# A change to a kernel

A Trainium2 kernel in raw Bass. Each change is traced through the code before it is run; then its result is given, and at the end why.

## The inputs

The reference program's inputs, by name, type and shape:

~~~text
x: float32 [50000, 64]
src: int32 [50000]
dst: int32 [50000]
edge_type_16: int32 [50000]
L0_gnn_weight: float32 [16, 64, 64]
L1_gnn_weight: float32 [8, 64, 64]
L1_gnn_w_comp: float32 [16, 8]
L1_gnn_h_bias: float32 [64]
L1_gnn_loop_weight: float32 [64, 64]
~~~

## The kernel

This version passes the check below. Parts that the changes do not touch are left out, as marked.

~~~python
from contextlib import ExitStack
import numpy as np
import concourse.bass as bass
from concourse import mybir
P = 128
D = 64
T = 4
RING = 4
A, B = 4, 4
WIN = 4
WINDOWS = ((0, 2), (40, 3), (80, WIN))
CUTS = tuple(n // RING for n, _ in WINDOWS[1:])
NG = 8
EPS = 1e-5
ALU = mybir.AluOpType
ACT = mybir.ActivationFunctionType
AX = mybir.AxisListType
F32 = mybir.dt.float32
BF16 = mybir.dt.bfloat16
I32 = mybir.dt.int32
I16 = mybir.dt.int16
U8 = mybir.dt.uint8
def padded_tiles(n):
    return -(-n // (P * NG)) * NG
class Step:
    def __init__(self, turn, u, total, past=0, least=None):
        self.fixed = isinstance(turn, int)
        self.turn, self.u, self.total, self.past = turn + u // RING, u % RING, total, past
        self.least = (turn if self.fixed else least) + u // RING
    def back(self, lag):
        return Step(self.turn, self.u - lag, self.total, self.past, self.least)
    @property
    def live(self):
        return not self.fixed or 0 <= RING * self.turn + self.u < self.total
    @property
    def n(self):
        return self.turn * RING + self.u
    def had(self, n):
        return not self.fixed or RING * self.turn + self.u >= n
    def count(self, each=1, ago=0):
        return (self.turn * RING + self.past * self.total + (self.u + 1 - ago)) * each
    def uses(self, each, ago=0):
        per_pass = (self.total - self.u + RING - 1) // RING
        return (self.turn + self.past * per_pass + (1 - ago)) * each
def window(s):
    n = RING * s.least + s.u
    return next(w for first, w in reversed(WINDOWS) if n >= first)
def pipeline(eng, total, lags, step, past=0, head=1, cuts=()):
    end = total // RING
    written = -(-lags // RING)
    for s in range(RING * head):
        step(Step(s // RING, s % RING, total, past))
    first = head
    for cut in (*cuts, end):
        if cut > first:
            with eng.Fori(first, cut) as turn:
                for u in range(RING):
                    step(Step(turn, u, total, past, first))
        if cut < end:
            for n in range(RING * cut, RING * (cut + written)):
                step(Step(n // RING, n % RING, total, past))
        first = cut + written
    for s in range(RING * end, total + lags):
        step(Step(s // RING, s % RING, total, past))
def two_layer_rgcn(nc, x, src_cols, dst_rows, dst_cols, type_rows, type_cols, W0, V1, comp1, bias1, loop1, out):
    N = x.shape[0]
    R = W0.shape[0]
    NB = V1.shape[0]
    NT = padded_tiles(N)
    NF = N // P
    NR = N - NF * P
    ET = dst_cols.shape[1]
    QUADS = ET // T
    GROUPS = NT // NG
    TPP = dst_rows.shape[1] // P
    EP = type_rows.shape[1]
    WC = WIN * D
    LAST = (NT - 1) * D
    assert R == A * B and A == 4 and ET % T == 0 and D * 2 == P
    assert QUADS * T == NT and NF // T == QUADS - 1 and NF % T and NR
    with ExitStack() as ctx:
        def sb(name, shape, dt=F32):
            return ctx.enter_context(nc.sbuf_tensor(name, shape, dt))
        def psum(name, shape):
            return ctx.enter_context(nc.psum_tensor(name, shape, F32))
        def sem(name):
            return ctx.enter_context(nc.semaphore(name))
        mask_dram = nc.dram_tensor("mask_dram", [A, ET * P], BF16).ap()
        span_dram = nc.dram_tensor("span_dram", [2, ET], I32).ap()
        x1_dram = nc.dram_tensor("x1_dram", [P, NT * D], F32).ap()
        h1_dram = nc.dram_tensor("h1_dram", [P * NT, D], F32).ap()
# ... lines 92 to 134 left out
        sums = sb("sums", [P, RING, NG])
        mean = sb("mean", [P, RING, NG])
        spread = sb("spread", [P, RING, NG])
        std = sb("std", [P, RING, NG])
        rstd = sb("rstd", [P, RING, NG])
# ... lines 140 to 149 left out
        hot = sb("hot", [P, 2, T, WIN * P], BF16)
        dense = sb("dense", [P, RING, NG * D])
        shown = sb("shown", [P, RING, NG * D])
        square_of_x1 = rows[:].rearrange("p (i r) t d -> p i (r t d)", i=2)
        hT_sb = masked[:].rearrange("p i q e -> p (i q) e")
        ps_t = [psum(f"ps_t{i}", [P, T * P]) for i in range(2)]
        ps_y = [psum(f"ps_y{i}", [P, T, B, D]) for i in range(2)]
        ps_w = [psum(f"ps_w{i}", [P, 2, WC]) for i in range(2)]
# ... lines 158 to 169 left out
        class Layer:
            def __init__(s, n):
# ... lines 172 to 180 left out
                s.shift_done = sem(f"shift_done{n}")
                s.twice_done = sem(f"twice_done{n}")
                s.turned = sem(f"turned{n}")
                s.masked_done = sem(f"masked_done{n}")
# ... lines 185 to 196 left out
                s.x_tail = sem(f"x_tail{n}")
                s.x_added = sem(f"x_added{n}")
                s.turn_lag = (2, 1)[n]
                s.prod_lag = s.turn_lag + 1
                s.pick_lag = s.turn_lag + 2
                s.win_lag = s.turn_lag + 3
                s.add_lag = s.turn_lag + 4
                s.head = 2
        layers = [Layer(0), Layer(1)]
        held = {name: sem(f"held_{name}") for name in ("pool", "sp", "dve")}
        x1_done = sem("x1_done")
        m_sum = sem("m_sum")
        m_mean = sem("m_mean")
        m_square = sem("m_square")
        m_spread = sem("m_spread")
        m_std = sem("m_std")
        m_rstd = sem("m_rstd")
        m_cent = sem("m_cent")
        m_h = sem("m_h")
        m_x1_out = [sem(f"m_x1_out{i}") for i in range(RING)]
        m_h_out = [sem(f"m_h_out{i}") for i in range(RING)]
        m_turned = sem("m_turned")
        m_hT = sem("m_hT")
        m_loop = sem("m_loop")
        m_acc = sem("m_acc")
        f_x1_in = [sem(f"f_x1_in{i}") for i in range(RING)]
        f_bias = sem("f_bias")
        f_sum = sem("f_sum")
        f_out = [sem(f"f_out{i}") for i in range(RING)]
        quads_by_window = [n for n, _ in WINDOWS] + [QUADS]
        edge_tiles_by_window = [(T * n, T * quads_by_window[i + 1], w) for i, (n, w) in enumerate(WINDOWS)]
        acc_tiles = acc[:].rearrange("p (t d) -> p t d", d=D)
        HT_LAG, ACC_LAG = 4, 6
        X_LAG = 4
        HALF_ACC = NT // 2 * D
        def dense_tiles(s):
            return dense[:, s.u].rearrange("p (t d) -> p t d", d=D)
        def loops(s):
            return ps_y[s.u % 2][:, 0:2].rearrange("n t b o -> n (t b o)").rearrange("n (j m) -> n j m", m=2 * D)
        def load_passes(eng, kind):
            return nc.values_load(passes[0:1, 0:1], engines=[kind], min_val=1, max_val=-(-NT // WINDOWS[0][1]),
                                  skip_runtime_bounds_check_because="a span of node tiles over WIN")
        def high(words):
            return words.bitcast(BF16).rearrange("... (d two) -> ... d two", two=2)[..., 1]
        def group_dram(table, n):
            return table[bass.ds(n * (NG * P), NG * P), :].rearrange("(t p) d -> p t d", p=P)
        def pass_start(eng, L, k):
            eng.wait_ge(L.start, k + 1)
        block = ctx.enter_context(nc.Block())
        @block.sync
        def _(sp):
            sp.dma_start(drow[:], dst_rows.rearrange("q (t e) -> q t e", e=P)).then_inc(edges_in, 16)
            sp.dma_start(type_r[:], type_rows).then_inc(edges_in, 16)
            sp.dma_start(dst_i[:], dst_cols).then_inc(edges_in, 16)
            sp.dma_start(type_c[:], type_cols).then_inc(edges_in, 16)
            sp.dma_start(src_i[:], src_cols).then_inc(src_in, 16)
            sp.wait_ge(c_dve, 4)
            sp.dma_start(span_dram.rearrange("h (q t) -> q h t", t=TPP), lohi[:]).then_inc(span_out, 16)
            sp.wait_ge(span_out, 16)
            sp.dma_start(span[0:1], span_dram.unsqueeze(0)).then_inc(span_in, 16)
            sp.dma_start(low_i[:], span_dram[0].unsqueeze(0).broadcast_to([P, ET])).then_inc(span_in, 16)
            sp.wait_ge(c_dve, 9)
            sp.dma_start(mask_dram.rearrange("a (q e) -> q a e", e=EP), mask_r[:]).then_inc(mask_out, 16)
            sp.wait_ge(mask_out, 16)
            def x_load(L, s):
                if not s.fixed or s.n < NF // T:
                    sp.dma_start(x_part[:, s.u],
                                 x[bass.ds(s.n * (T * P), T * P), :].rearrange("(t p) d -> p t d", p=P)).then_inc(L.x_in[s.u], 16)
                else:
                    sp.dma_start(x_part[:, s.u, 0:NF % T],
                                 x[s.n * T * P:NF * P, :].rearrange("(t p) d -> p t d", p=P)).then_inc(L.x_in[s.u], 16)
                    sp.dma_start(x_part[0:NR, s.u, NF % T], x[NF * P:N, :]).then_inc(L.x_tail, 16)
            def edge_loads(L, layer, index):
                passes_r = load_passes(sp, mybir.EngineType.SP)
                def step(s):
                    if s.live:
                        if s.had(RING):
                            sp.wait_ge(L.rows_in[s.u], s.uses(16 * T, ago=1))
                            sp.sem_inc(held["sp"], 1)
                        sp.dma_start(idx[:, s.u], index[:, bass.ds(s.n * T, T)]).then_inc(L.idx_in[s.u], 16)
                    m = s.back(L.turn_lag)
                    if m.live:
                        if m.had(RING):
                            sp.wait_ge(L.masked_done, m.count(ago=RING))
                            sp.sem_inc(held["sp"], 1)
                        for p in range(2):
                            for a2 in range(2):
                                sp.dma_start(
                                    mask[a2 * D:a2 * D + D, m.u, p],
                                    mask_dram[2 * p + a2, bass.ds(m.n * (T * P), T * P)].unsqueeze(0)
                                    .broadcast_to([D, T * P])).then_inc(L.mask_in[m.u], 16)
                    if layer == 0 and m.live:
                        if m.had(RING):
                            sp.wait_ge(L.x_added, m.count(ago=RING))
                            sp.sem_inc(held["sp"], 1)
                        x_load(L, m)
                    c = s.back(L.turn_lag + 1)
                    if c.live:
                        if c.had(RING):
                            sp.wait_ge(L.chosen, c.count(each=B - 1, ago=RING))
                            sp.sem_inc(held["sp"], 1)
                        sp.dma_start(sel[:, c.u], is_b[:, bass.ds(c.n * T, T)]).then_inc(L.sel_in[c.u], 16)
                with sp.Fori(0, passes_r) as k:
                    pass_start(sp, L, k)
                    pipeline(sp, QUADS, L.turn_lag + 1, step, k, head=L.head)
            sp.wait_ge(ready, 1)
            sp.wait_ge(src_in, 16)
            edge_loads(layers[0], 0, src_i)
            def mid(s):
                b = s.back(3)
                if b.live:
                    if b.fixed and b.n == 0:
                        sp.wait_ge(x1_done, 1)
                    columns = bass.ds(b.n * (NG * D), NG * D)
                    if b.had(RING):
                        sp.wait_ge(m_acc, b.count(ago=RING))
                        sp.sem_inc(held["sp"], 1)
                    sp.dma_start(x1_dram[:, columns], acc[:, columns]).then_inc(m_x1_out[b.u], 16)
                    sp.wait_ge(m_h, b.count())
                    sp.sem_inc(held["sp"], 1)
                    sp.dma_start(h1_columns[:, columns], shown[:, b.u]).then_inc(m_h_out[b.u], 16)
            h1_columns = h1_dram.rearrange("(p t) d -> p (t d)", p=P)
            pipeline(sp, GROUPS, 3, mid, head=2)
            edge_loads(layers[1], 1, src_h)
            for u in range(RING):
                sp.wait_ge(m_x1_out[u], 16 * ((GROUPS - u + RING - 1) // RING))
                sp.wait_ge(m_h_out[u], 16 * ((GROUPS - u + RING - 1) // RING))
            def last(s):
                if s.live:
                    if s.had(RING):
                        sp.wait_ge(f_out[s.u], s.uses(16, ago=1))
                        sp.sem_inc(held["sp"], 1)
                    sp.dma_start(dense[:, s.u], x1_dram[:, bass.ds(s.n * (NG * D), NG * D)]).then_inc(f_x1_in[s.u], 16)
                w = s.back(2)
                if w.live:
                    sp.wait_ge(f_sum, w.count())
                    sp.sem_inc(held["sp"], 1)
                    whole = not w.fixed or (w.n + 1) * NG <= NF
                    tiles = dense[:, w.u].rearrange("p (t d) -> p t d", d=D)
                    if whole:
                        sp.dma_start(group_dram(out, w.n), tiles).then_inc(f_out[w.u], 16)
                    else:
                        t0 = NF - w.n * NG
                        if t0:
                            sp.dma_start(out[w.n * NG * P:NF * P, :].rearrange("(t p) d -> p t d", p=P),
                                         tiles[:, 0:t0]).then_inc(f_out[w.u], 16)
                        if NR:
                            sp.dma_start(out[NF * P:N, :], tiles[0:NR, t0]).then_inc(f_out[w.u], 16)
            pipeline(sp, GROUPS, 2, last)
            ends = [16 * ((GROUPS - u + RING - 1) // RING) for u in range(RING)]
            ends[(GROUPS - 1) % RING] += 16 * ((NF > (GROUPS - 1) * NG) + (NR > 0) - 1)
            for u in range(RING):
                sp.wait_ge(f_out[u], ends[u])
        @block.gpsimd
        def _(pool):
            nc.gpsimd.memset(loopw[:], 0.0).then_inc(made, 1)
            nc.gpsimd.memset(zero[:], 0.0).then_inc(zero_made, 1)
            nc.gpsimd.iota(iota_i[:], pattern=[[1, WIN * P]], base=0, channel_multiplier=0).then_inc(made, 1)
            nc.gpsimd.iota(row_i[:], pattern=[[0, 1]], base=0, channel_multiplier=1).then_inc(made, 1)
            nc.gpsimd.memset(eps[:], EPS).then_inc(made, 1)
            nc.gpsimd.memset(one[:], 1.0).then_inc(made, 1)
            nc.gpsimd.memset(first_pass[:], 1.0).then_inc(made, 1)
            nc.gpsimd.memset(acc[:, 0:HALF_ACC], 0.0).then_inc(acc_zero, 1)
            def gathers(L, layer, table):
                passes_r = load_passes(pool, mybir.EngineType.Pool)
                def gather(s):
                    if not s.live:
                        return
                    pool.wait_ge(L.idx_in[s.u], s.uses(16))
                    if s.had(RING):
                        pool.wait_ge(L.twice_done, s.count(ago=RING))
                    pool.sem_inc(held["pool"], 1)
                    for t in range(T):
                        nc.gpsimd.indirect_dma_start(
                            out=rows[:, s.u, t], out_offset=None, in_=table,
                            in_offset=bass.IndirectOffsetOnAxis(ap=idx[:, s.u, t:t + 1], axis=0),
                        ).then_inc(L.rows_in[s.u], 16)
                with pool.Fori(0, passes_r) as k:
                    pass_start(pool, L, k)
                    pipeline(pool, QUADS, 0, gather, k, head=2)
            pool.wait_ge(ready, 1)
            gathers(layers[0], 0, x)
            def mid(s):
                if s.had(RING):
                    pool.wait_ge(m_h, s.count(ago=RING))
                pool.wait_ge(m_mean, s.count())
                nc.gpsimd.tensor_tensor(dense_tiles(s), acc_tiles[:, bass.ds(s.n * NG, NG)],
                                        mean[:, s.u].unsqueeze(2).broadcast_to([P, NG, D]),
                                        ALU.subtract).then_inc(m_cent, 1)
            pipeline(pool, GROUPS, 0, mid)
            for u in range(RING):
                pool.wait_ge(m_h_out[u], 16 * ((GROUPS - u + RING - 1) // RING))
            gathers(layers[1], 1, h1_dram)
        @block.tensor
        def _(pe):
            def edge_products(L, weights, layer):
                passes_r = load_passes(pe, mybir.EngineType.PE)
                def turn_rows(s):
                    pe.wait_ge(L.twice_done, s.count())
                    if s.had(2):
                        pe.wait_ge(L.masked_done, s.count(ago=2))
                    for t in range(T):
                        mm = pe.transpose(ps_t[s.u % 2][:, t * P:t * P + P],
                                          twice[:, s.u % 2, t].rearrange("e a d -> e (a d)"), ident[:])
                    mm.then_inc(L.turned, 1)
                def products(s):
                    pe.wait_ge(L.masked_done, s.count())
                    if s.had(2):
                        pe.wait_ge(L.chosen, s.count(each=B - 1, ago=2))
                    for t in range(T):
                        for p in range(2):
                            mm = pe.matmul(ps_y[s.u % 2][:, t].rearrange("e b o -> e (b o)"),
                                           masked[:, s.u % 2, p, t * P:t * P + P],
                                           weights(p), start=(p == 0), stop=(p == 1))
                    mm.then_inc(L.prod_done, 1)
                def windows(s):
                    pe.wait_ge(L.hot_done, s.count())
                    pe.wait_ge(L.low_done, s.count())
                    for h in range(2):
                        if s.had(1):
                            pe.wait_ge(L.added, s.count(each=T, ago=1) - (2 - 2 * h))
                        for j in range(2):
                            t = 2 * h + j
                            parts = high(msg[:, s.u % 2, t]), high(rest[:, s.u % 2, t]), low[:, s.u % 2, t]
                            for w in range(window(s)):
                                for n, part in enumerate(parts):
                                    mm = pe.matmul(ps_w[h][:, j, w * D:w * D + D],
                                                   hot[:, s.u % 2, t, w * P:w * P + P],
                                                   part, start=(n == 0), stop=(n == 2))
                        mm.then_inc(L.win_done, 1)
                def step(s):
                    turned, made_, won = s.back(L.turn_lag), s.back(L.prod_lag), s.back(L.win_lag)
                    if turned.live:
                        turn_rows(turned)
                    if made_.live:
                        products(made_)
                    if won.live:
                        windows(won)
                with pe.Fori(0, passes_r) as k:
                    pass_start(pe, L, k)
                    pipeline(pe, QUADS, L.win_lag, step, k, head=L.head, cuts=CUTS)
            pe.wait_ge(ready, 1)
            pe.wait_ge(w0_in, 16 * 4)
            edge_products(layers[0], lambda p: w0[:, p].rearrange("k b o -> k (b o)"), 0)
            pe.wait_ge(const_in, 16 * 9)
            def mid(s):
                t = s.back(3)
                if t.live:
                    pe.wait_ge(m_h, t.count())
                    if t.had(2):
                        pe.wait_ge(m_hT, t.count(ago=2))
                    for j in range(NG // 2):
                        mm = pe.transpose(ps_t[t.u % 2][:, j * P:j * P + P], shown[:, t.u, j * P:j * P + P], ident[:])
                    mm.then_inc(m_turned, 1)
                b = s.back(4)
                if b.live:
                    pe.wait_ge(m_hT, b.count())
                    if b.had(2):
                        pe.wait_ge(m_acc, b.count(ago=2))
                    for j in range(NG // 2):
                        mm = pe.matmul(loops(b)[:, j], hT_sb[:, b.u, j * P:j * P + P],
                                       loopw[:].rearrange("k a o -> k (a o)"), start=True, stop=True)
                    mm.then_inc(m_loop, 1)
            pipeline(pe, GROUPS, 4, mid, head=2)
            edge_products(layers[1], lambda p: w1[:, p * B:p * B + B].rearrange("k b o -> k (b o)"), 1)
        @block.scalar
        def _(act):
# ... lines 464 to 470 left out
            for a2 in range(2):
                half_p = slice(a2 * D, a2 * D + D)
                for p in range(2):
                    act.dma_start(comp[half_p, p * B:p * B + B],
                                  comp_split[a2, p].unsqueeze(0).broadcast_to([D, B, NB])).then_inc(const_in, 16)
                act.dma_start(v1[half_p], v_split).then_inc(const_in, 16)
                act.dma_start(loopw[half_p, a2], loop1).then_inc(const_in, 16)
            act.dma_start(bias[:], bias1.unsqueeze(0).broadcast_to([P, D])).then_inc(const_in, 16)
            act.wait_ge(zero_made, 1)
            rest_acc = acc[:, HALF_ACC:]
            act.activation(rest_acc, zero[:, 0:1].broadcast_to([P, rest_acc.shape[1]]), ACT.Copy).then_inc(acc_zero, 1)
            act.wait_ge(ready, 1)
            def edge_scalars(L, layer):
                passes_r = load_passes(act, mybir.EngineType.Activation)
                def total_rows(s):
                    act.wait_ge(L.rows_in[s.u], s.uses(16 * T))
                    for t in range(T):
                        a = act.activation(scratch[:, 0, t], rows[:, s.u, t], ACT.Copy,
                                           accum_out=total[:, s.u % 2, t:t + 1])
                    a.then_inc(L.total_done, 1)
                def negate(s):
                    act.wait_ge(L.total_done, s.count())
                    if s.had(2):
                        act.wait_ge(L.shift_done, s.count(ago=2))
                    act.activation(negm[:, s.u % 2], total[:, s.u % 2], ACT.Copy,
                                   scale=-1.0 / D).then_inc(L.negm_done, 1)
                def square(s):
                    act.wait_ge(L.negm_done, s.count())
                    for t in range(T):
                        a = act.activation(scratch[:, 1, t], rows[:, s.u, t], ACT.Square, bias=negm[:, s.u % 2, t:t + 1],
                                           accum_out=squares[:, s.u % 2, t:t + 1])
                    a.then_inc(L.squares_done, 1)
                def deviation(s):
                    act.wait_ge(L.squares_done, s.count())
                    if s.had(2):
                        act.wait_ge(L.rstd_done, s.count(ago=2))
                    act.activation(std[:, s.u % 2, 0:T], squares[:, s.u % 2], ACT.Sqrt,
                                   scale=1.0 / D, bias=eps[:]).then_inc(L.std_done, 1)
                def normalize(s):
                    act.wait_ge(L.shift_done, s.count())
                    if s.had(2):
                        act.wait_ge(L.turned, s.count(ago=2))
                    for t in range(T):
                        a = act.activation(twice[:, s.u % 2, t], rows[:, s.u, t].unsqueeze(1).broadcast_to([P, 2, D]), ACT.Relu,
                                           scale=rstd[:, s.u % 2, t:t + 1], bias=shift[:, s.u % 2, t:t + 1])
                    a.then_inc(L.twice_done, 1)
                def double(s):
                    act.wait_ge(L.rows_in[s.u], s.uses(16 * T))
                    if s.had(2):
                        act.wait_ge(L.turned, s.count(ago=2))
                    act.activation(twice[:, s.u % 2], rows[:, s.u].unsqueeze(2).broadcast_to([P, T, 2, D]),
                                   ACT.Copy).then_inc(L.twice_done, 1)
                def far(s):
                    if s.had(2):
                        act.wait_ge(L.win_done, s.count(each=2, ago=2))
                    nodes = window(s) * P
                    for t in range(T):
                        a = act.activation(hot[:, s.u % 2, t, 0:nodes], iota[:, 0:nodes], ACT.Abs,
                                           bias=rel[:, bass.ds(s.n * T + t, 1)])
                    a.then_inc(L.far_done, 1)
                def one_hot(s):
                    act.wait_ge(L.far_done, s.count())
                    tiles = hot[:, s.u % 2, :, 0:window(s) * P]
                    act.activation(tiles, tiles, ACT.Relu, scale=-1.0, bias=one[:]).then_inc(L.hot_done, 1)
                def first(s):
                    act.wait_ge(L.prod_done, s.count())
                    if s.had(2):
                        act.wait_ge(L.win_done, s.count(each=2, ago=2))
                    act.activation(msg[:, s.u % 2], ps_y[s.u % 2][:, :, 0], ACT.Copy).then_inc(L.first_done, 1)
                def step(s):
                    if s.back(L.pick_lag).live:
                        first(s.back(L.pick_lag))
                        if layer == 1:
                            far(s.back(L.pick_lag))
                            one_hot(s.back(L.pick_lag))
                    if layer == 1 and s.live:
                        double(s)
                    if layer == 0 and s.live:
                        total_rows(s)
                        negate(s)
                    if layer == 0 and s.back(1).live:
                        normalize(s.back(1))
                    if layer == 0 and s.live:
                        square(s)
                        deviation(s)
                with act.Fori(0, passes_r) as k:
                    pass_start(act, L, k)
                    pipeline(act, QUADS, L.pick_lag, step, k, head=L.head, cuts=CUTS)
            edge_scalars(layers[0], 0)
            def mid(s):
                q = s.back(1)
                if q.live:
                    act.wait_ge(m_cent, q.count())
                    if q.had(2):
                        act.wait_ge(m_spread, q.count(ago=2))
                    act.activation(square_of_x1[:, q.u % 2], dense[:, q.u], ACT.Square).then_inc(m_square, 1)
                c = s.back(HT_LAG)
                if c.live:
                    if c.had(RING):
                        act.wait_ge(m_loop, c.count(ago=RING))
                    act.wait_ge(m_turned, c.count())
                    act.activation(hT_sb[:, c.u], ps_t[c.u % 2][:], ACT.Copy).then_inc(m_hT, 1)
                e = s.back(ACC_LAG)
                if e.live:
                    act.wait_ge(m_loop, e.count())
                    act.wait_ge(m_x1_out[e.u], e.uses(16))
                    act.activation(acc[:, bass.ds(e.n * (NG * D), NG * D)],
                                   loops(e).rearrange("n j m -> n (j m)"), ACT.Copy).then_inc(m_acc, 1)
                b = s.back(2)
                if b.live:
                    act.wait_ge(m_spread, b.count())
                    if b.had(RING):
                        act.wait_ge(m_rstd, b.count(ago=RING))
                    act.activation(std[:, b.u], spread[:, b.u], ACT.Sqrt, scale=1.0 / D, bias=eps[:]).then_inc(m_std, 1)
            pipeline(act, GROUPS, ACC_LAG, mid, head=3)
            edge_scalars(layers[1], 1)
        @block.vector
        def _(dve):
            steps = [0]
            def done(ins):
                steps[0] += 1
                ins.then_inc(c_dve, 1)
                dve.wait_ge(c_dve, steps[0])
            dve.wait_ge(edges_in, 16 * 4)
            dve.wait_ge(src_in, 16)
            done(dve.tensor_reduce(lohi[:, 0], drow[:], AX.X, ALU.min))
            done(dve.tensor_scalar(lohi[:, 0], lohi[:, 0], P.bit_length() - 1, None, ALU.arith_shift_right))
            done(dve.tensor_reduce(lohi[:, 1], drow[:], AX.X, ALU.max))
            done(dve.tensor_scalar(lohi[:, 1], lohi[:, 1], P.bit_length() - 1, None, ALU.arith_shift_right))
            done(dve.tensor_scalar(type_a[:], type_r[:], B.bit_length() - 1, None, ALU.arith_shift_right))
            for a in range(A):
                done(dve.tensor_scalar(mask_r[:, a], type_a[:], float(a), None, ALU.is_equal))
            done(dve.tensor_scalar(type_b[:], type_c[:], B - 1, None, ALU.bitwise_and))
            for b in range(B):
                done(dve.tensor_scalar(is_b[:, :, b], type_b[:], float(b), None, ALU.is_equal))
            dve.wait_ge(made, 6)
            done(dve.tensor_copy(iota[:], iota_i[:]))
            done(dve.tensor_copy(row[:], row_i[:]))
            done(dve.tensor_scalar(ident[:], iota[:, 0:P], row[:, 0:1], None, ALU.is_equal))
            dve.wait_ge(span_in, 32)
            done(dve.tensor_tensor(wide[0:1], span[0:1, 1], span[0:1, 0], ALU.subtract))
            for e0, e1, w in edge_tiles_by_window:
                part = wide[0:1, e0:e1]
                by, bits = {2: (1, 1), 3: (171, 9), 4: (1, 2)}[w]
                assert all(by * n >> bits == n // w for n in range(NT))
                done(dve.tensor_scalar(part, part, by, None, ALU.mult))
                done(dve.tensor_scalar(part, part, bits, None, ALU.arith_shift_right))
            done(dve.tensor_reduce(widest[0:1], wide[0:1], AX.X, ALU.max))
            done(dve.tensor_scalar(passes[0:1], widest[0:1], 1, None, ALU.add))
            dve.nop().then_inc(layers[0].start, 1)
            dve.nop().then_inc(ready, 1)
            def edge_sums(L, layer):
                passes_r = load_passes(dve, mybir.EngineType.DVE)
                def invert(s):
                    i = s.u % 2
                    dve.wait_ge(L.std_done, s.count())
                    if s.had(2):
                        dve.wait_ge(L.twice_done, s.count(ago=2))
                    dve.reciprocal(rstd[:, i, 0:T], std[:, i, 0:T]).then_inc(L.rstd_done, 1)
                def offset(s):
                    i = s.u % 2
                    dve.wait_ge(L.rstd_done, s.count())
                    dve.wait_ge(L.negm_done, s.count())
                    dve.tensor_tensor(shift[:, i], negm[:, i], rstd[:, i, 0:T], ALU.mult).then_inc(L.shift_done, 1)
                def mask_rows(s, p):
                    i = s.u % 2
                    if p == 0:
                        dve.wait_ge(L.turned, s.count())
                        dve.wait_ge(L.mask_in[s.u], s.uses(16 * 4))
                        if s.had(2):
                            dve.wait_ge(L.prod_done, s.count(ago=2))
                    m = dve.tensor_tensor(masked[:, i, p], ps_t[i][:], mask[:, s.u, p], ALU.mult)
                    if p:
                        m.then_inc(L.masked_done, 1)
                def choose(s, b):
                    i = s.u % 2
                    if b == 1:
                        dve.wait_ge(L.first_done, s.count())
                        dve.wait_ge(L.sel_in[s.u], s.uses(16))
                        dve.sem_inc(held["dve"], 1)
                    elif layer == 1:
                        dve.wait_ge(L.chosen, s.count(each=B - 1) - (B - b))
                        dve.sem_inc(held["dve"], 1)
                    dve.copy_predicated(msg[:, i], sel[:, s.u, :, b:b + 1].broadcast_to([P, T, D]),
                                        ps_y[i][:, :, b]).then_inc(L.chosen, 1)
                def split_rest(s):
                    i = s.u % 2
                    dve.wait_ge(L.chosen, s.count(each=B - 1))
                    dve.tensor_tensor(rest[:, i], msg[:, i], high(msg[:, i]), ALU.subtract).then_inc(L.rest_done, 1)
                def split_low(s):
                    i = s.u % 2
                    dve.wait_ge(L.rest_done, s.count())
                    dve.tensor_tensor(low[:, i], rest[:, i], high(rest[:, i]), ALU.subtract).then_inc(L.low_done, 1)
                def one_hot(s, t):
                    i = s.u % 2
                    if t == 0 and s.had(2):
                        dve.wait_ge(L.win_done, s.count(each=2, ago=2))
                    if t % 2:
                        dve.wait_ge(L.chosen, s.count(each=B - 1) - (1 - t // 2) - 1)
                    nodes = window(s) * P
                    h = dve.tensor_scalar(hot[:, i, t, 0:nodes], iota[:, 0:nodes], rel[:, bass.ds(s.n * T + t, 1)],
                                          None, ALU.is_equal)
                    if t == T - 1:
                        h.then_inc(L.hot_done, 1)
                def add_x(s):
                    dve.wait_ge(L.x_in[s.u], s.uses(16))
                    if s.fixed and s.n == NF // T:
                        dve.wait_ge(L.x_tail, (s.past + 1) * 16)
                    before = s.back(X_LAG)
                    if before.live:
                        dve.wait_ge(L.added, before.count(each=T))
                    if s.had(1):
                        dve.wait_ge(L.x_added, s.count(ago=1))
                    to = acc[:, bass.ds(s.n * (T * D), T * D)]
                    dve.scalar_tensor_tensor(to, x_part[:, s.u].rearrange("p t d -> p (t d)"), first_pass[:, 0:1],
                                             to, ALU.mult, ALU.add).then_inc(L.x_added, 1)
                def add_window(s, t, at):
                    if t % 2 == 0:
                        dve.wait_ge(L.win_done, s.count(each=2) - (1 - t // 2))
                    before = s.back(1 - X_LAG)
                    if layer == 0 and t == 0 and before.live:
                        dve.wait_ge(L.x_added, before.count())
                    if s.had(1) or t > 0:
                        dve.wait_ge(L.added, s.count(each=T) - (T - t))
                    columns = window(s) * D
                    to = acc[:, bass.ds(at, columns)]
                    dve.tensor_tensor(to, ps_w[t // 2][:, t % 2, 0:columns], to, ALU.add).then_inc(L.added, 1)
                def step(s):
                    turned, x_of, picked, won = (
# ... lines 700 to 708 left out
                    if lw:
                        at = nc.values_load_multi_w_load_instructions(
                            off[:, bass.ds(won.n, 1)].rearrange("p q t -> p (q t)"), engines=[mybir.EngineType.DVE],
                            min_val=0, max_val=LAST,
                            skip_runtime_bounds_check_because="the windows are held to acc where they are set")[1]
# ... lines 714 to 740 left out
                with dve.Fori(0, passes_r) as k:
                    pipeline(dve, QUADS, L.add_lag - 1, step, k, head=L.head, cuts=CUTS)
                    dve.wait_ge(L.added, (k + 1) * (QUADS * T))
                    if layer == 0:
                        dve.wait_ge(L.x_added, (k + 1) * QUADS)
                        dve.memset(first_pass[:], 0.0).then_inc(L.moved, 1)
                    for e0, e1, w in edge_tiles_by_window:
                        by = float(w * P) if layer else float(-w * P)
                        dve.tensor_scalar(rel[:, e0:e1], rel[:, e0:e1], by, None, ALU.add).then_inc(L.moved, 1)
                        part = off[:, e0 // T:e1 // T]
                        dve.tensor_scalar(part, part, w * D, LAST, ALU.add, ALU.min).then_inc(L.moved, 1)
                    dve.wait_ge(L.moved, (k + 1) * (2 * len(WINDOWS) + (layer == 0)))
                    dve.nop().then_inc(L.start, 1)
            done(dve.tensor_copy(low_f[:], low_i[:]))
            done(dve.tensor_copy(rel[:], dst_i[:]))
            done(dve.scalar_tensor_tensor(rel0[:], low_f[:], float(-P), rel[:], ALU.mult, ALU.add))
            by_quad = span[0:1, 0].rearrange("p (q t) -> p q t", t=T)
            done(dve.tensor_scalar(off0[:], by_quad, D, None, ALU.mult))
            done(dve.tensor_copy(rel[:], rel0[:]))
            done(dve.tensor_copy(off[:], off0[:]))
            done(dve.tensor_scalar(wide[:], src_i[:], P - 1, None, ALU.bitwise_and))
            done(dve.tensor_scalar(wide[:], wide[:], NT, None, ALU.mult))
            done(dve.tensor_scalar(src_h[:], src_i[:], P.bit_length() - 1, None, ALU.arith_shift_right))
            done(dve.tensor_tensor(src_h[:], src_h[:], wide[:], ALU.add))
            dve.wait_ge(const_in, 16 * 9)
            for c in range(NB):
                to = w1 if c == 0 else wt
                done(dve.tensor_tensor(to[:], v1[:, c].unsqueeze(1).broadcast_to([P, 2 * B, D]),
                                       comp[:, :, c:c + 1].broadcast_to([P, 2 * B, D]), ALU.mult))
                if c:
                    done(dve.tensor_tensor(w1[:], w1[:], wt[:], ALU.add))
            dve.wait_ge(acc_zero, 2)
            edge_sums(layers[0], 0)
            dve.nop().then_inc(x1_done, 1)
            def mid(s):
                m, q, h = s.back(1), s.back(3), s.back(4)
                if m.live:
                    dve.wait_ge(m_sum, m.count())
                    if m.had(RING):
                        dve.wait_ge(m_cent, m.count(ago=RING))
                    dve.tensor_scalar(mean[:, m.u], sums[:, m.u], 1.0 / D, None, ALU.mult).then_inc(m_mean, 1)
                if s.live:
                    if s.had(RING):
                        dve.wait_ge(m_mean, s.count(ago=RING))
                    dve.tensor_reduce(sums[:, s.u], acc_tiles[:, bass.ds(s.n * NG, NG)], AX.X, ALU.add).then_inc(m_sum, 1)
                if h.live:
                    dve.wait_ge(m_std, h.count())
                    if h.had(RING):
                        dve.wait_ge(m_h, h.count(ago=RING))
                    dve.reciprocal(rstd[:, h.u], std[:, h.u]).then_inc(m_rstd, 1)
                    dve.wait_ge(m_rstd, h.count())
                    if h.had(RING):
                        dve.wait_ge(m_h_out[h.u], h.uses(16, ago=1))
                        dve.wait_ge(m_turned, h.count(ago=RING))
                    dve.scalar_tensor_tensor(shown[:, h.u].rearrange("p (t d) -> p t d", d=D), dense_tiles(h), 0.0,
                                             rstd[:, h.u].unsqueeze(2).broadcast_to([P, NG, D]),
                                             ALU.max, ALU.mult).then_inc(m_h, 1)
                if q.live:
                    dve.wait_ge(m_square, q.count())
                    if q.had(RING):
                        dve.wait_ge(m_std, q.count(ago=RING))
                    dve.tensor_reduce(spread[:, q.u], square_of_x1[:, q.u % 2].rearrange("p (t d) -> p t d", d=D),
                                      AX.X, ALU.add).then_inc(m_spread, 1)
            pipeline(dve, GROUPS, 4, mid, head=2)
            done(dve.tensor_scalar(rel[:], rel0[:], -1.0, None, ALU.mult))
            done(dve.tensor_copy(off[:], off0[:]))
            dve.nop().then_inc(layers[1].start, 1)
            dve.wait_ge(m_acc, GROUPS)
            edge_sums(layers[1], 1)
            def last(s):
                if s.live:
                    part = acc_tiles[:, bass.ds(s.n * NG, NG)]
                    dve.tensor_tensor(part, part, bias[:].unsqueeze(1).broadcast_to([P, NG, D]),
                                      ALU.add).then_inc(f_bias, 1)
                b = s.back(1)
                if b.live:
                    dve.wait_ge(f_bias, b.count())
                    dve.wait_ge(f_x1_in[b.u], b.uses(16))
                    tiles = dense[:, b.u]
                    dve.scalar_tensor_tensor(tiles, acc[:, bass.ds(b.n * (NG * D), NG * D)], 0.0, tiles,
                                             ALU.max, ALU.add).then_inc(f_sum, 1)
            pipeline(dve, GROUPS, 1, last)
_OUTS = [((50000, 64), "float32")]
def kernel(x, src, dst, edge_type_16, L0_gnn_weight, L1_gnn_weight, L1_gnn_w_comp, L1_gnn_h_bias, L1_gnn_loop_weight):
# ... lines 825 to 828 left out
    n, e, rels = x.shape[0], src.shape[0], np.asarray(L0_gnn_weight).shape[0]
    tiles = padded_tiles(e)
    filled = [np.concatenate([v, np.full(tiles * P - e, c, np.int32)])
              for v, c in ((src, 0), (dst, n - 1), (kind, rels))]
    cols = [np.ascontiguousarray(v.reshape(tiles, P).T) for v in filled]
    arrays = {
        "x": x, "src_cols": cols[0], "dst_rows": filled[1].reshape(-1, T * P), "dst_cols": cols[1],
# ... lines 836 to 841 left out
    args = [nc.dram_tensor(k, v.shape, mybir.dt.from_np(v.dtype), kind="ExternalInput").ap() for k, v in arrays.items()]
    args += [nc.dram_tensor(f"out_{i}", s, mybir.dt.from_np(np.dtype(d)), kind="ExternalOutput").ap()
             for i, (s, d) in enumerate(_OUTS)]
    two_layer_rgcn(nc, *args)
    r = run_bass_kernel_spmd(nc, [arrays], core_ids=[0])
    return r.results[0]["out_0"]
~~~

## The check

Each version is built for the chip and then run in the instruction-level simulator with its race detector on. The run must end, and the outputs must be finite and agree with the reference within bounds. A version can fail by a data race, a semaphore race, a deadlock, NaN or inf, wrong values, a read of memory that it has not written, or a refusal by the build. The simulator fills memory that was never written with NaN and refuses most reads of bytes that still belong to an earlier tile. The race detector takes semaphore waits and drains, with what follows from them, as order. Queue order serves between TensorE's matmuls and transposes, except in the row-tile case below; on another engine it does not order a compute instruction's write after an earlier compute instruction's read, whatever the distance. It also counts as data races, when nothing orders them, two engines on one PSUM bank and 32-partition quadrant, reads included; two matmuls from different row tiles of one tiling mode into one bank and quadrant; and two Pool instructions in which different Q7 cores both read or both write the same 16 partitions, the cores being counted from each operand's start partition. A wait on an engine's compute instruction covers its earlier compute instructions. Most reads of SBUF or PSUM bytes last written under another tensor's name are refused, padding included.

## Change 1, to the kernel above

~~~diff
--- before.py
+++ after.py
@@ -212,7 +212,7 @@
         m_std = sem("m_std")
         m_rstd = sem("m_rstd")
         m_cent = sem("m_cent")
-        m_h = sem("m_h")
+        m_h = [sem(f"m_h{i}") for i in range(2)]
         m_x1_out = [sem(f"m_x1_out{i}") for i in range(RING)]
         m_h_out = [sem(f"m_h_out{i}") for i in range(RING)]
         m_turned = sem("m_turned")
@@ -231,6 +231,8 @@
         HALF_ACC = NT // 2 * D
         def dense_tiles(s):
             return dense[:, s.u].rearrange("p (t d) -> p t d", d=D)
+        def halves(s):
+            return s.turn * (RING // 2) + (s.u // 2 + 1)
         def loops(s):
             return ps_y[s.u % 2][:, 0:2].rearrange("n t b o -> n (t b o)").rearrange("n (j m) -> n j m", m=2 * D)
         def load_passes(eng, kind):
@@ -312,7 +314,7 @@
                         sp.wait_ge(m_acc, b.count(ago=RING))
                         sp.sem_inc(held["sp"], 1)
                     sp.dma_start(x1_dram[:, columns], acc[:, columns]).then_inc(m_x1_out[b.u], 16)
-                    sp.wait_ge(m_h, b.count())
+                    sp.wait_ge(m_h[b.u % 2], halves(b))
                     sp.sem_inc(held["sp"], 1)
                     sp.dma_start(h1_columns[:, columns], shown[:, b.u]).then_inc(m_h_out[b.u], 16)
             h1_columns = h1_dram.rearrange("(p t) d -> p (t d)", p=P)
@@ -376,14 +378,28 @@
                     pipeline(pool, QUADS, 0, gather, k, head=2)
             pool.wait_ge(ready, 1)
             gathers(layers[0], 0, x)
-            def mid(s):
-                if s.had(RING):
-                    pool.wait_ge(m_h, s.count(ago=RING))
-                pool.wait_ge(m_mean, s.count())
-                nc.gpsimd.tensor_tensor(dense_tiles(s), acc_tiles[:, bass.ds(s.n * NG, NG)],
-                                        mean[:, s.u].unsqueeze(2).broadcast_to([P, NG, D]),
-                                        ALU.subtract).then_inc(m_cent, 1)
-            pipeline(pool, GROUPS, 0, mid)
+            def mid(n):
+                if n < GROUPS:
+                    if n >= RING:
+                        pool.wait_ge(m_h[n % 2], (n - RING) // 2 + 1)
+                    pool.wait_ge(m_mean, n + 1)
+                    tiles = dense[:, n % RING].rearrange("p (t d) -> p t d", d=D)
+                    nc.gpsimd.tensor_tensor(tiles, acc_tiles[:, n * NG:(n + 1) * NG],
+                                            mean[:, n % RING].unsqueeze(2).broadcast_to([P, NG, D]),
+                                            ALU.subtract).then_inc(m_cent, 1)
+                h = n - 3
+                if h >= 0 and h % 2:
+                    r = h % RING
+                    pool.wait_ge(m_rstd, h + 1)
+                    if h >= RING:
+                        pool.wait_ge(m_h_out[r], 16 * (h // RING))
+                        pool.wait_ge(m_turned, h - RING + 1)
+                    tiles = dense[:, r].rearrange("p (t d) -> p t d", d=D)
+                    nc.gpsimd.tensor_tensor(shown[:, r].rearrange("p (t d) -> p t d", d=D), tiles,
+                                            rstd[:, r].unsqueeze(2).broadcast_to([P, NG, D]),
+                                            ALU.mult).then_inc(m_h[1], 1)
+            for n in range(GROUPS + 3):
+                mid(n)
             for u in range(RING):
                 pool.wait_ge(m_h_out[u], 16 * ((GROUPS - u + RING - 1) // RING))
             gathers(layers[1], 1, h1_dram)
@@ -442,7 +458,7 @@
             def mid(s):
                 t = s.back(3)
                 if t.live:
-                    pe.wait_ge(m_h, t.count())
+                    pe.wait_ge(m_h[t.u % 2], halves(t))
                     if t.had(2):
                         pe.wait_ge(m_hT, t.count(ago=2))
                     for j in range(NG // 2):
@@ -519,7 +535,7 @@
                     if s.had(2):
                         act.wait_ge(L.turned, s.count(ago=2))
                     act.activation(twice[:, s.u % 2], rows[:, s.u].unsqueeze(2).broadcast_to([P, T, 2, D]),
-                                   ACT.Copy).then_inc(L.twice_done, 1)
+                                   ACT.Relu).then_inc(L.twice_done, 1)
                 def far(s):
                     if s.had(2):
                         act.wait_ge(L.win_done, s.count(each=2, ago=2))
@@ -569,7 +585,7 @@
                     if c.had(RING):
                         act.wait_ge(m_loop, c.count(ago=RING))
                     act.wait_ge(m_turned, c.count())
-                    act.activation(hT_sb[:, c.u], ps_t[c.u % 2][:], ACT.Copy).then_inc(m_hT, 1)
+                    act.activation(hT_sb[:, c.u], ps_t[c.u % 2][:], ACT.Relu).then_inc(m_hT, 1)
                 e = s.back(ACC_LAG)
                 if e.live:
                     act.wait_ge(m_loop, e.count())
@@ -773,12 +789,13 @@
             edge_sums(layers[0], 0)
             dve.nop().then_inc(x1_done, 1)
             def mid(s):
-                m, q, h = s.back(1), s.back(3), s.back(4)
-                if m.live:
-                    dve.wait_ge(m_sum, m.count())
-                    if m.had(RING):
-                        dve.wait_ge(m_cent, m.count(ago=RING))
-                    dve.tensor_scalar(mean[:, m.u], sums[:, m.u], 1.0 / D, None, ALU.mult).then_inc(m_mean, 1)
+                q, h = s.back(3), s.back(4)
+                if q.live:
+                    dve.wait_ge(m_square, q.count())
+                    if q.had(RING):
+                        dve.wait_ge(m_std, q.count(ago=RING))
+                    dve.tensor_reduce(spread[:, q.u], square_of_x1[:, q.u % 2].rearrange("p (t d) -> p t d", d=D),
+                                      AX.X, ALU.add).then_inc(m_spread, 1)
                 if s.live:
                     if s.had(RING):
                         dve.wait_ge(m_mean, s.count(ago=RING))
@@ -786,21 +803,20 @@
                 if h.live:
                     dve.wait_ge(m_std, h.count())
                     if h.had(RING):
-                        dve.wait_ge(m_h, h.count(ago=RING))
+                        dve.wait_ge(m_h[h.u % 2], halves(h.back(RING)))
                     dve.reciprocal(rstd[:, h.u], std[:, h.u]).then_inc(m_rstd, 1)
+                if s.live:
+                    if s.had(RING):
+                        dve.wait_ge(m_cent, s.count(ago=RING))
+                    dve.wait_ge(m_sum, s.count())
+                    dve.tensor_scalar(mean[:, s.u], sums[:, s.u], 1.0 / D, None, ALU.mult).then_inc(m_mean, 1)
+                if h.live and h.u % 2 == 0:
                     dve.wait_ge(m_rstd, h.count())
                     if h.had(RING):
                         dve.wait_ge(m_h_out[h.u], h.uses(16, ago=1))
                         dve.wait_ge(m_turned, h.count(ago=RING))
-                    dve.scalar_tensor_tensor(shown[:, h.u].rearrange("p (t d) -> p t d", d=D), dense_tiles(h), 0.0,
-                                             rstd[:, h.u].unsqueeze(2).broadcast_to([P, NG, D]),
-                                             ALU.max, ALU.mult).then_inc(m_h, 1)
-                if q.live:
-                    dve.wait_ge(m_square, q.count())
-                    if q.had(RING):
-                        dve.wait_ge(m_std, q.count(ago=RING))
-                    dve.tensor_reduce(spread[:, q.u], square_of_x1[:, q.u % 2].rearrange("p (t d) -> p t d", d=D),
-                                      AX.X, ALU.add).then_inc(m_spread, 1)
+                    dve.tensor_tensor(shown[:, h.u].rearrange("p (t d) -> p t d", d=D), dense_tiles(h),
+                                      rstd[:, h.u].unsqueeze(2).broadcast_to([P, NG, D]), ALU.mult).then_inc(m_h[0], 1)
             pipeline(dve, GROUPS, 4, mid, head=2)
             done(dve.tensor_scalar(rel[:], rel0[:], -1.0, None, ALU.mult))
             done(dve.tensor_copy(off[:], off0[:]))
~~~

### Trace

1. Hunks in order.
 - `m_h` becomes two semaphores, `m_h0` and `m_h1`.
 - `halves(s)` is added: `s.turn * 2 + (s.u // 2 + 1)`.
 - SP `mid` waits on `m_h[b.u % 2]`.
 - Pool `mid` becomes a Python loop over n = 0..51. It keeps the centring into `dense` and gains `shown` for odd h = n-3, with waits on `m_rstd`, `m_h_out` and `m_turned`, and increments `m_h[1]`.
 - PE `mid` waits on `m_h[t.u % 2]`.
 - ACT `double` and the copy into `hT_sb` change from Copy to Relu.
 - DVE `mid` reorders to spread(s-3), sums(s), rstd(s-4), mean(s), shown(s-4). The last runs for even groups only, is now a plain product, and increments `m_h[0]`.

2. Sizes. N = 50000 gives NF = 390, NR = 80, NT = 49*8 = 392, GROUPS = 49. DVE runs fixed steps 0..7, `Fori` turns 2..11 (steps 8..47), then 48..52.

3. Does `halves` count correctly? Group n is the (n//2+1)-th of its parity. With n = 4*turn+u this is 2*turn + u//2 + 1: n=0 gives 1, n=1 gives 1, n=7 gives 4, n=48 gives 25. `h.back(RING)` has u-4, so `u // RING` = -1: the turn drops by one and u is kept. For h=9 it gives group 5, count 3, which is right. Pool's `(n - RING) // 2 + 1` gives 1 at n=4 and 23 at n=48 (group 44). These agree.

4. Are all groups produced? Pool reaches odd h from n=4 (h=1) to n=50 (h=47), 24 groups. DVE makes even h 0..48, 25 groups, the last at step 52. In the `Fori`, h.u has the parity of h and is a Python number, so the `if` resolves at build time. Each `m_h` half has one incrementing engine, so different engines' increments cannot meet one wait.

5. Values. The old result was max(cent,0)*rstd; now `shown` = cent*rstd, with rstd positive because `eps` is inside the Sqrt. Who reads it? The PE transpose into `ps_t`, followed by `hT_sb` with `ACT.Relu`; Relu is elementwise and commutes with a transpose. The other reader is the DMA into `h1_dram`, gathered into `rows` in layer 1. There only `double` reads `rows` (`if layer == 1 and s.live: double(s)`); `total_rows`, `square` and `normalize` are gated on layer 0. `double` now applies Relu. Both paths get exactly one Relu, and `last` takes its residual from `x1_dram`, untouched.

6. Pool reads `dense` slot h%4 that Pool itself wrote at step h. The Trainium skill's GPSIMD page warns that consecutive Pool instructions are no barrier, so is there a wait? `pool.wait_ge(m_rstd, h + 1)`: rstd(h) waited on `m_std`, Sqrt(h) on `m_spread`, spread(h) on `m_square`, and Square(h) on `m_cent` h+1. The write is thus complete before the read, and the same wait orders rstd. All operands start at partition 0, so each core stays on its own 16 partitions.

7. Overwriting `dense`: cent(n) replaces group n-4. Its readers were ACT Square(n-4) and shown(n-4). `pool.wait_ge(m_h[n % 2], ...)` covers shown(n-4), whose producer had already passed `m_rstd`, hence `m_square`. For n=5, Pool waits for its own shown(1) through `m_h[1] >= 1`. This holds for both parities.

8. Overwriting `shown`: slots 0 and 2 are DVE's, 1 and 3 Pool's. Pool h=5: `m_h_out[1] >= 16*(5//4)` = 16 and `m_turned >= 2`, that is, groups 0 and 1 transposed. Both prior readers are done. At h=47 it is 16*11, the eleven uses of slot 3 through group 43, and `m_turned >= 44`. The next DMA on `m_h_out[r]` is issued only after `m_h[1]` of h, which follows this wait, so no later increments mix in. DVE keeps the original lines for even h.

9. Overwriting `rstd`: rstd(h) waits on `m_h[h.u % 2]` for group h-4, whichever engine read it. `mean(s)` waits on `m_cent` for s-4 and on `m_sum` for s. `sums(s)` waits on `m_mean` for s-4, which covers DVE's own earlier read. `spread(q)` still waits on `m_std`, and `std` still waits on `m_rstd`.

10. Early writes into buffers that layer 0 used: `rstd` and `std`. Sqrt(0) waits on `m_spread` 1, a DVE increment later than DVE's layer-0 reads. rstd(0) waits on `m_std` 1, after ACT's layer-0 `normalize`. The moved mean touches only `sums` and `mean`.

11. Deadlock? Pool at even n blocks on rstd(n-3), DVE step n+1, before cent(n+1). On DVE step n+1, the items before rstd are spread(n-2), needing cent(n-2), already issued; and sums(n+1), needing only `m_mean` of n-3. mean(n+1) comes after rstd and needs cent(n-3). rstd(n-3) needs Sqrt(n-3) from ACT step n-1, which needs spread(n-3) from DVE step n.
 That ACT step also needs cent(n-2), transpose(n-5) and loop(n-7). Transpose(n-5) needs shown(n-5), an odd group, from Pool step n-2. No edge returns to Pool step n.

12. First trip by hand, n=4: Pool needs shown(0) for cent(4). DVE step 4 does spread(1), sums(4), rstd(0), mean(4) with `m_cent >= 1`, shown(0). Then cent(4) runs, and DVE step 5 reaches rstd(1) for Pool's h=1. Middle, n=20: h=17 needs DVE step 21; its spread(18) needs cent(18), past. Last, n=50: rstd(47) at DVE step 51, whose spread(48) needs cent(48), issued at n=48. All three advance.

13. SP: group b waits on `m_acc` for b-4, made at ACT step b+2. Shown groups needed up to there ask for `m_h_out` of groups at most b-5, already issued. No cycle closes through SP either.

14. PE and later phases. ACT's overwrite of `acc` columns e waits on `m_loop`, behind transpose(e), behind `m_h` of e, behind cent(e), so Pool's read is ordered. Pool's gathers wait for all `m_h_out`, hence every `m_h`, so every spread has read `square_of_x1` before `rows` is refilled. DVE's `m_acc, GROUPS` orders `hT_sb` before `masked`. SP waited for both halves of `m_h` before it reloads `dense` in `last`.

15. Legality. Pool's operands are SBUF tensors in the same form as its subtraction, so the skill's ban on GpSimd in PSUM is not touched. ACT may read PSUM in the Relu. Relu is already used in the kernel, and `ACT.Square` without bias already builds. One semaphore is added and no memory. The omitted declarations are unchanged by the diff.

16. Forecast: the riskiest new access is Pool's read of `dense` and write of `shown` for odd groups. The `m_rstd`, `m_h_out` and `m_turned` waits close it, and `m_h[1]` guards reuse of `dense` and `rstd`. The new cross-engine wait is acyclic because DVE emits rstd before mean. No fault was found, and a pass is expected.

Verdict before the run: it passes the check (chance of passing: 91 in 100).

### Result

The version passed the check. It also gave the right result on a Trainium2 chip.

## Why change 1 passed

A near version deadlocked:

~~~text
DeadlockException: Deadlock detected!
simulate(): machine quiescent with 32 timeline(s) still parked — deadlock:
  core 0 I-13428: parked on SemWait { wait: SyncWait { sync_type: semaphore, id: 204, ant_name: Some("m_std"), wait_mode: sem_ge_imm, wait_value: Some(4), wait_reg: None }, receive_overhead_ns: 7 }
  core 0 I-1401: parked on SemWait { wait: SyncWait { sync_type: semaphore, id: 208, ant_name: Some("m_h1"), wait_mode: sem_ge_imm, wait_value: Some(1), wait_reg: None }, receive_overhead_ns: 8 }
[cut]
~~~

From that version to this one:

~~~diff
--- before.py
+++ after.py
@@ -388,5 +388,5 @@
                                             mean[:, n % RING].unsqueeze(2).broadcast_to([P, NG, D]),
                                             ALU.subtract).then_inc(m_cent, 1)
-                h = n - 4
+                h = n - 3
                 if h >= 0 and h % 2:
                     r = h % RING
@@ -399,5 +399,5 @@
                                             rstd[:, r].unsqueeze(2).broadcast_to([P, NG, D]),
                                             ALU.mult).then_inc(m_h[1], 1)
-            for n in range(GROUPS + 4):
+            for n in range(GROUPS + 3):
                 mid(n)
             for u in range(RING):
~~~

The easiest place to break is Pool waiting for its own product. Before `dense` slot 1 is rewritten, the centring for n=5 waits on `m_h[n % 2]` for `(5 - 4) // 2 + 1` = 1, which is shown(1). Pool itself now increments `m_h[1]`. That increment must stand earlier in Pool's program. With `h = n - 3`, shown(1) is emitted at n=4, after cent(4) and before the n=5 wait. In general shown(n-4) is emitted at step n-1.

In the near version, `h = n - 4` puts shown(1) at n=5, after the wait that needs it. I-1401, parked on `m_h1` for 1, is likely that Pool wait, PE's wait before transpose(1) or SP's wait before it stores shown(1); the message does not name the engine. The `m_std` wait for 4 is likely DVE's rstd(3): without shown(1), PE cannot transpose group 1, ACT stops at `m_turned` 2 in its step 5, and Sqrt(3), emitted later in that step, never issues.

The rule comes from the code and the message: an engine's wait cannot be met by its own later instruction. Before the change DVE made every `shown`, so Pool's centring wait depended on another engine.

Data order still holds through `m_rstd`, `m_h_out` and `m_turned` before Pool's product.

The trace in hindsight. Step 11 decided it: "Pool at even n blocks on rstd(n-3), DVE step n+1, before cent(n+1)" puts shown(n-3) ahead of the centring that waits for it. Step 7 met the very wait ("Pool waits for its own shown(1)") but closed it without saying that shown(1) is emitted at n=4.

Step 16 is false in its reason: "acyclic because DVE emits rstd before mean". From another engine mean(n+1) needs only `m_cent` for group n-3, emitted long before, so placing it ahead of rstd would close no cycle (not run). The protecting fact is `h = n - 3`.

The recounted numbers of the other steps stand. The run settles the open point of steps 11 to 13: no deadlock occurs. The chip result was also right. No step hung on left-out lines.

To carry over. When work is moved onto an engine that already waits for that work's result before reusing a ring slot, run the loop by hand and check that the producing instruction is emitted before the first such wait, here shown(n-4) before cent(n).
